# A change to a kernel

A Trainium2 kernel in raw Bass for eight cores. Each change is traced through the code before it is run; then its result is given, and at the end why.

## The inputs

From the reference program:

~~~python
kernel_name = 'mk_perceiver_d1_seqx_r2_bfb7d6'
~~~

The reference program's inputs, by name, type and shape, before any split over the cores:

~~~text
x: float32 [16, 64, 512]
ctx_768: float32 [16, 512, 384]
L0_xattn_Wq: float32 [512, 512]
L0_xattn_bq: float32 [512]
L0_xattn_Wk: float32 [384, 512]
L0_xattn_bk: float32 [512]
L0_xattn_Wv: float32 [384, 512]
L0_xattn_bv: float32 [512]
L0_xattn_Wo: float32 [512, 512]
L0_xattn_bo: float32 [512]
L0_attn_w_qkv: float32 [512, 3072]
L0_attn_w_out: float32 [1024, 512]
L0_attn_b_out: float32 [512]
L0_attn_ln_gamma: float32 [512]
L0_attn_ln_beta: float32 [512]
L0_ffn_W_fc: float32 [2048, 512]
L0_ffn_b_fc: float32 [2048]
L0_ffn_A_fc: float32 [16, 512]
L0_ffn_B_fc: float32 [2048, 16]
L0_ffn_W_proj: float32 [512, 2048]
L0_ffn_b_proj: float32 [512]
L0_ffn_A_proj: float32 [16, 2048]
L0_ffn_B_proj: float32 [512, 16]
~~~

## The kernel

This version passes the check below. Parts that the changes do not touch are left out, as marked.

~~~python
from contextlib import ExitStack
import numpy as np
import concourse.bass as bass
from concourse import mybir
from concourse.alu_op_type import AluOpType as ALU
ACT = mybir.ActivationFunctionType
F32 = mybir.dt.float32
F32R = mybir.dt.float32r
I32 = mybir.dt.int32
X, XY = mybir.AxisListType.X, mybir.AxisListType.XY
CORES = 8
P = 128
DMA = 16
BANK = 512
SBUF_FROM, SBUF_TO = 16512, 229144
B, Q, S, D, C = 2, 64, 512, 512, 384
TOK = B * Q
DC, CC, SC = D // P, C // P, S // P
HEADS, LHEADS, DH = 16, 32, 32
PAIRS = HEADS // 2
INNER = LHEADS * DH
G = INNER // P
F = 2048
FT = F // P
R = 16
LR = 32
# ... lines 27 to 31 left out
VW = DH + 1
# ... lines 33 to 36 left out
NORM_EPS = (1e-5, 1e-5, 1e-6, 1e-5)
PIECES = (4, 5, 0, 1, 2, 3)
class Arena:
    def __init__(self, nc, at, to):
        self.nc, self.at, self.to = nc, at, to
    def place(self, name, shape, dtype=F32):
        size = 4 * int(np.prod(shape[1:]))
        t = self.nc.alloc_sbuf_tensor_at(name, shape, dtype, offset=self.at)
        self.last = self.at
        self.at += -(-size // 32) * 32
        assert self.at <= self.to, (name, self.at, self.to)
        return t
    def over(self, name, shape, dtype):
        return self.nc.alloc_sbuf_tensor_at(name, shape, dtype, offset=self.last)
def perceiver(nc, a, out):
    with ExitStack() as st:
        def sem(name):
            return st.enter_context(nc.semaphore(name))
        pairs = [st.enter_context(nc.psum_tensor(f"banks{i}", [P, 2, BANK], F32)) for i in range(4)]
        keep = Arena(nc, SBUF_FROM, SBUF_TO)
        place = keep.place
# ... lines 58 to 71 stand in the diff
        ctxsum, ctxmean, uniform = place("ctxsum", [P, CC, B]), place("ctxmean", [P, CC, B]), place("uniform", [P, DC, B])
        mean_parts, both_parts = place("mean_parts", [P, CC, 2, B], F32R), place("both_parts", [2 * B, B])
        lowest = place("lowest", [P, 1])
        bounds = [place(f"bounds{i}", [P, 1]) for i in range(2)]
        rawmax = [place(f"rawmax{i}", [P, 1]) for i in range(2)]
        negmax = [place(f"negmax{i}", [P, 1]) for i in range(2)]
# ... lines 78 to 83 left out
        hscale, unscale = place("hscale", [P, 1]), place("unscale", [P, LR])
        no_use = place("no_use", [P, 1])
        aT_raw = place("aT_raw", [P, DC + FT, R])
        mid_at = keep.at
        wq, wo, wqkv = place("wq", [P, DC, D]), place("wo", [P, DC, D]), place("wqkv", [P, 6, DC, BANK])
        mid_to = keep.at
# ... lines 90 to 93 left out
        act_of = Arena(nc, rows_of.at, mid_to)
        xT_high, xT_low = act_of.place("xT_high", [P, DC, TOK], F32R), act_of.place("xT_low", [P, DC, TOK], F32R)
        h_high, h_low = act_of.place("h_high", [P, FT, TOK], F32R), act_of.place("h_low", [P, FT, TOK], F32R)
        aT, b_pj = act_of.place("aT", [P, DC, 2 * R], F32R), act_of.place("b_pj", [3 * LR, D], F32R)
        u_fc, u_pj = act_of.place("u_fc", [3 * LR, TOK], F32R), act_of.place("u_pj", [3 * LR, TOK], F32R)
        u_raw, u_rows = act_of.place("u_raw", [LR, TOK]), act_of.place("u_rows", [P, LR])
        o_rows = act_of.place("o_rows", [P, D])
        bpj_raw = act_of.over("bpj_raw", [3 * LR, D], F32)
        first_pieces = Arena(nc, mid_to - 16 * 1024, mid_to)
        assert act_of.at <= first_pieces.at
        h_rows = first_pieces.place("h_rows", [P, F])
        bfc_raw = first_pieces.over("bfc_raw", [3 * LR, F], F32)
        b_fc = first_pieces.place("b_fc", [3 * LR, F], F32R)
        ffw_at = keep.at
        wfc_raw = place("wfc_raw", [P, DC, F])
        wfc = keep.over("wfc", [P, DC, F], F32R)
        wpj_raw = place("wpj_raw", [P, FT, D + 2 * R])
        wpj = keep.over("wpj", [P, FT, D + 2 * R], F32R)
        early = Arena(nc, ffw_at, keep.at)
        wkh, wk_raw = early.place("wkh", [P, DC, CC, P], F32R), early.place("wk_raw", [P, DC, CC, P])
        wkl = early.over("wkl", [P, DC, CC, P], F32R)
        cth, ctl, ctx_raw = [], [], []
        for b in range(B):
            cth.append(early.place(f"cth{b}", [P, CC, S], F32R))
            ctx_raw.append(early.place(f"ctx_raw{b}", [P, CC, S]))
            ctl.append(early.over(f"ctl{b}", [P, CC, S], F32R))
# ... lines 120 to 122 left out
        work_at = keep.at
        work_to = SBUF_TO
        cross = Arena(nc, work_at, work_to)
        keys[0] = cross.place("keys0", [P, PAIRS, S], F32R)
        vals = [cross.place(f"vals{b}", [P, SC, HEADS, VW]) for b in range(B)]
        at = cross.place("at", [P, DC, B, Q])
        bq_rows = cross.over("bq_rows", [DC, P], F32)
        q_high, q_low = (cross.place(n, [P, PAIRS, B, 2 * Q], F32R) for n in ("q_high", "q_low"))
# ... lines 131 to 136 stand in the diff
        lvals = [latent.place(f"lvals{b}", [P, LHEADS // 2, 2, DH]) for b in range(B)]
        lprobs = latent.place("lprobs", [P, G, 4, Q])
        lprobsT = latent.place("lprobsT", [P, LHEADS // 2, TOK])
        louts = latent.place("louts", [P, G, TOK])
        y_rows = latent.place("y_rows", [P, D])
        U, S_ps, T_ps, O_ps = ([pair[:, i, :] for i in range(2)] for pair in pairs)
        lscore_banks = (pairs[0], pairs[3])
        norm_banks = (O_ps[1], T_ps[0])
        y_banks, y2_banks = (O_ps[0], T_ps[1]), (U[0], U[1])
        wk_loaded, ctx0_loaded = [sem(f"wk_loaded{i}") for i in range(3)], [sem(f"ctx0_loaded{c}") for c in range(CC)]
        ctx1_loaded, wv_loaded, x_loaded, wq_loaded, wo_loaded = (sem(n) for n in ("ctx1_loaded", "wv_loaded", "x_loaded", "wq_loaded", "wo_loaded"))
        cols_loaded, bq_loaded, rows_loaded, rows_copied = sem("cols_loaded"), sem("bq_loaded"), sem("rows_loaded"), sem("rows_copied")
        rest_loaded, rest_seen = [sem(f"rest_loaded{i}") for i in range(RING)], sem("rest_seen")
        wqkv_loaded, wout_loaded = [sem(f"wqkv_loaded{i}") for i in range(6)], sem("wout_loaded")
        wfc_loaded, wpj_loaded = [sem(f"wfc_loaded{i}") for i in range(4)], [sem(f"wpj_loaded{i}") for i in range(4)]
        lora_loaded, bfc_loaded, bpj_loaded, stored = sem("lora_loaded"), sem("bfc_loaded"), sem("bpj_loaded"), sem("stored")
        ident_ready, ones_set, consts_set = sem("ident_ready"), sem("ones_set"), sem("consts_set")
        wk_high, wk_low, ctx_high, ctx_low, wv_high, wv_low = (sem(n) for n in ("wk_high", "wk_low", "ctx_high", "ctx_low", "wv_high", "wv_low"))
        mean_ready = sem("mean_ready")
        half_seen, moments_ready, eps_added, rstd_ready, xn_ready, xn_turned, xnT_ready = sem("half_seen"), sem("moments_ready"), sem("eps_added"), sem("rstd_ready"), sem("xn_ready"), sem("xn_turned"), sem("xnT_ready")
        raw_used, q_ready, q_is_high, q_spread = sem("raw_used"), sem("q_ready"), sem("q_is_high"), sem("q_spread")
        unit_ready, k_high, k_low, v_ready = sem("unit_ready"), sem("k_high"), sem("k_low"), sem("v_ready")
        scores_ready, rawmax_ready, max_ready, exp_done, clamped = (sem(n) for n in ("scores_ready", "rawmax_ready", "max_ready", "exp_done", "clamped"))
        turned, pv_ready, sum_inverted, out_taken = (sem(n) for n in ("turned", "pv_ready", "sum_inverted", "out_taken"))
        probs_copied = sem("probs_copied")
# ... lines 162 to 171 stand in the diff
        a_high, a_low, bfc_high, bpj_high, bfc_low, bpj_low = (sem(n) for n in ("a_high", "a_low", "bfc_high", "bpj_high", "bfc_low", "bpj_low"))
        u_ready, u_step, u_packed, u_summed = (sem(n) for n in ("u_ready", "u_step", "u_packed", "u_summed"))
        xT_is_high, xT_is_low = sem("xT_is_high"), sem("xT_is_low")
        h_ready, gelu_done, h_turned, h_is_high, h_is_low = (sem(n) for n in ("h_ready", "gelu_done", "h_turned", "h_is_high", "h_is_low"))
        hscale_ready, unscale_ready, unscale_turned = sem("hscale_ready"), sem("unscale_ready"), sem("unscale_turned")
        halves_set, half_out, z_ready, o_ready = sem("halves_set"), sem("half_out"), sem("z_ready"), sem("o_ready")
# ... lines 178 to 184 left out
        WK_PARTS = slice(0, 1), slice(1, 2), slice(2, DC)
        def own(e):
            return slice(64 * e, 64 * e + 64)
        def unit_bank(w):
            return (U + S_ps)[w] if w < DC else U[w % 2]
# ... lines 190 to 196 left out
        def output_half(i):
            return slice((1 - i) * D // 2, (2 - i) * D // 2)
# ... lines 199 to 202 left out
        def latent_values(k, b, e):
            to = lvals[b][64 * e:64 * e + 64, 8 * k:8 * k + 8, e, :]
            return to, S_ps[k][64 * b:64 * b + 64, :].rearrange("p (j e d) -> p j e d", j=8, e=2)[:, :, e, :]
        def all_maxima(w):
            return (S_ps[1], S_ps[0])[w][:, 0:P]
        def octet(o):
            return lprobs[:, 4 * (o // 2):4 * (o // 2) + 4, 2 * (o % 2):2 * (o % 2) + 2, :]
        def queries(r):
            return T_ps[1][32 * r:32 * r + 32, :].rearrange("p (c b q) -> p c b q", c=DC, b=B)
# ... lines 212 to 219 left out
        def _(sp):
            for c in range(CC):
                sp.dma_start(ctx_raw[0][:, c, :], a["ctx"][:, 0, c, :]).then_inc(ctx0_loaded[c], DMA)
            sp.dma_start(wk_raw[:, WK_PARTS[1]], a["wk"][:, WK_PARTS[1]]).then_inc(wk_loaded[1], DMA)
            sp.dma_start(col_biases[:], a["col_biases"]).then_inc(cols_loaded, DMA)
            sp.dma_start(bq_rows[:], a["bq"]).then_inc(bq_loaded, DMA)
            sp.dma_start(wk_raw[:, WK_PARTS[2]], a["wk"][:, WK_PARTS[2]]).then_inc(wk_loaded[2], DMA)
# ... lines 227 to 232 stand in the diff
                    sp.wait_ge(*seen(i - RING))
                sp.dma_start(buffer(i)[:], a["rest"][:, i * REST:(i + 1) * REST]).then_inc(rest_loaded[(i + 2) % RING], DMA)
            for piece, last in zip(PIECES, (9, 9, 11, 12, 13, 13)):
                sp.wait_ge(*seen(last))
                sp.dma_start(wqkv[:, piece], a["wqkv"][:, piece]).then_inc(wqkv_loaded[piece], DMA)
                if piece == PIECES[1]:
                    sp.dma_start(wo[:], a["wo"]).then_inc(wo_loaded, DMA)
            sp.dma_start(aT_raw[:], a["aT"]).then_inc(lora_loaded, DMA)
            sp.wait_ge(unit_ready, len(UNITS))
            for i in range(4):
                sp.dma_start(wfc_raw[:, i, :], a["wfc"][:, i, :]).then_inc(wfc_loaded[i], DMA)
            sp.wait_ge(scores_ready, PAIRS)
            sp.dma_start(wout[:], a["wout"]).then_inc(wout_loaded, DMA)
            sp.wait_ge(scores_ready, B * PAIRS)
            sp.wait_ge(uniform_turned, 1)
            for i in range(4):
                sp.dma_start(wpj_raw[:, 4 * i:4 * i + 4, 0:D], a["wpj"][:, 4 * i:4 * i + 4, :]).then_inc(wpj_loaded[i], DMA)
            sp.wait_ge(piece_ready, 2)
            sp.dma_start(bfc_raw[:], a["b_fc"]).then_inc(bfc_loaded, DMA)
            sp.wait_ge(piece_ready, 6)
            sp.dma_start(bpj_raw[:], a["b_pj"]).then_inc(bpj_loaded, DMA)
            for i in range(2):
                sp.wait_ge(o_ready, i + 1)
                cols = output_half(i)
                sp.dma_start(out[:, cols], o_rows[:, cols]).then_inc(stored, DMA)
            sp.wait_ge(stored, 2 * DMA)
        @block.gpsimd
        def _(pool):
            pool.memset(ident[:], 0.0).then_inc(ident_ready, 1)
            pool.wait_ge(ident_ready, 1)
            pool.affine_select(out=ident[:], in_=ident[:], compare_op=ALU.not_equal, fill=1.0, base=0,
                               pattern=[[-1, P]], channel_multiplier=1).then_inc(ident_ready, 1)
            pool.memset(q_high[:].bitcast(F32), 0.0).then_inc(consts_set, 1)
            pool.memset(q_low[:].bitcast(F32), 0.0).then_inc(consts_set, 1)
            pool.memset(power[:], -0.5).then_inc(consts_set, 1)
# ... lines 268 to 273 stand in the diff
                pool.tensor_tensor(rstd[:], variance[:], power[:], ALU.pow).then_inc(rstd_ready, 1)
            invert_deviation(0)
            invert_deviation(1)
            pool.wait_ge(xn_ready, 4)
            pool.wait_ge(pv_ready, B * PAIRS)
            for b in range(B):
                pool.memset(lvals[b][:], 0.0).then_inc(lvals_zeroed, 1)
            pool.wait_ge(rows_copied, 2)
            pool.tensor_tensor(resid[:], resid[:], beta_rows[:], ALU.add).then_inc(beta_added, 1)
            def lnormalise(o):
                pool.wait_ge(lsum_inverted, o + 1)
                pool.tensor_tensor(octet(o), octet(o), rowsum[o % 2][:].unsqueeze(3).to_broadcast((P, 4, 2, Q)), ALU.mult).then_inc(lnormed, 1)
            def fc_whole(i):
                pool.wait_ge(fc_rounded, 2 * i + 2)
                pool.tensor_scalar(wfc[:, i, :], wfc_raw[:, i, :], -MAGIC, 1.0, ALU.add, ALU.mult).then_inc(fc_ready, 1)
# ... lines 289 to 299 left out
            rows = slice(2 * LR, 3 * LR)
            pool.tensor_tensor(b_pj[rows], bpj_raw[rows], b_pj[rows].bitcast(F32), ALU.subtract).then_inc(bpj_low, 1)
        @block.scalar
        def _(act):
            def unit(w):
# ... lines 305 to 309 left out
                else:
                    act.copy(vals[b][:, u, :, 0:DH], unit_bank(w)[:].rearrange("p (h d) -> p h d", h=HEADS)).then_inc(v_ready, 1)
            def take_norm(k):
                for half in range(2):
                    act.wait_ge(xn_turned, 2 * k + half + 1)
                    act.copy(xnT[:, 2 * half:2 * half + 2, :], turned_norm(half)).then_inc(xnT_ready, 1)
            def exponentials(n):
# ... lines 317 to 320 left out
                act.activation(probs[n % 2][:], S_ps[n % 2][:], ACT.Exp, bias=negmax[n % 2][:],
                               accum_out=nansum[:, n:n + 1]).then_inc(exp_done, 1)
            def high_keys_weights(part):
                act.wait_ge(wk_loaded[part], DMA)
                act.copy(wkh[:, WK_PARTS[part]], wk_raw[:, WK_PARTS[part]]).then_inc(wk_high, 1)
            def first_high_context(c):
                act.wait_ge(ctx0_loaded[c], DMA)
                act.activation(cth[0][:, c, :], ctx_raw[0][:, c, :], ACT.Copy, accum_out=ctxsum[:, c, 0:1]).then_inc(ctx_high, 1)
            def high_context(c):
                act.wait_ge(ctx1_loaded, DMA)
                act.activation(cth[1][:, c, :], ctx_raw[1][:, c, :], ACT.Copy, accum_out=ctxsum[:, c, 1:2]).then_inc(ctx_high, 1)
# ... lines 332 to 334 left out
            act.dma_start(resid[:], a["x"]).then_inc(x_loaded, DMA)
# ... lines 336 to 347 left out
            act.copy(wvh[:], wv_raw[:]).then_inc(wv_high, 1)
# ... lines 349 to 356 left out
            for r in (2, 3):
                act.copy(high_queries(r, r ^ 2), high_queries(r, r).bitcast(F32)).then_inc(q_is_high, 1)
            unit(4)
            def copy_turned(n):
# ... lines 361 to 363 left out
                act.copy(probsT[n % 2][:], T_ps[n % 2][:]).then_inc(probs_copied, 1)
            high_context(1)
            unit(5)
            for n in range(B * PAIRS):
                exponentials(n)
                if n in BESIDE:
                    unit(BESIDE[n])
                if n >= 1:
# ... lines 372 to 377 stand in the diff
            take_norm(1)
            act.wait_ge(rows_spread, 2)
            act.copy(beta_rows[:], U[1][:]).then_inc(rows_copied, 1)
            def piece(k):
                act.wait_ge(piece_ready, k + 1)
                i = (0, 2, 1, 3)[k]
                act.copy(qkT[:, 4 * i:4 * i + 4, :], by_chunk((S_ps + T_ps)[k][:])).then_inc(piece_copied, 1)
            def values(k):
                act.wait_ge(piece_ready, 5 + k)
                act.wait_ge(lvals_zeroed, B)
                for b, e in ((0, 0), (0, 1), (1, 0), (1, 1)):
                    to, bank = latent_values(k, b, e)
                    act.copy(to, bank).then_inc(lvals_ready, 1)
# ... lines 391 to 394 left out
            def copy_lturned(o):
                act.wait_ge(lturned, o + 1)
                act.copy(lprobsT[:, 4 * o:4 * o + 4, :], by_chunk(T_ps[o % 2][:])).then_inc(lturned_copied, 1)
            def take_louts(half):
                act.wait_ge(lpv_ready, half + 1)
                act.copy(louts[:, 4 * half:4 * half + 4, :], by_chunk(S_ps[half][:])).then_inc(louts_ready, 1)
            def fc_round(i, halves=(0, 1)):
                cols = slice(halves[0] * F // 2, (halves[-1] + 1) * F // 2)
                act.activation(wfc_raw[:, i, cols], wfc_raw[:, i, cols], ACT.Copy, scale=winv[:, 0:1], bias=MAGIC).then_inc(fc_rounded, len(halves))
# ... lines 404 to 423 left out
            act.copy(aT[:, :, 0:R], aT_raw[:, 0:DC]).then_inc(a_high, 1)
# ... lines 425 to 460 left out
        def _(dve):
            def half_statistics(src, half):
                dve.bn_stats(stats[:, half, :], src).then_inc(half_seen, 1)
            def moments_of_halves(k):
                dve.wait_ge(half_seen, 2 * k + 2)
                dve.bn_aggr(moments[:], stats[:]).then_inc(moments_ready, 1)
                dve.wait_ge(moments_ready, k + 1)
                dve.tensor_scalar(variance[:], moments[:, 1:2], NORM_EPS[k], None, ALU.add).then_inc(eps_added, 1)
            def normalise():
                for half in range(2):
                    cols = slice(half * D // 2, (half + 1) * D // 2)
                    dve.tensor_scalar(xn[:, cols], resid[:, cols], moments[:, 0:1], rstd[:], ALU.subtract, ALU.mult).then_inc(xn_ready, 1)
            def low(dst, raw, high, done):
                dve.tensor_tensor(dst, raw, high.bitcast(F32), ALU.subtract).then_inc(done, 1)
# ... lines 475 to 502 left out
            for half in range(2):
                half_statistics(resid[:, half * D // 2:(half + 1) * D // 2], half)
            first_low_context(0)
            moments_of_halves(0)
# ... lines 507 to 517 left out
            low(wvl[:], wv_raw[:], wvh[:], wv_low)
# ... lines 519 to 525 left out
            def maximum(n):
                dve.wait_ge(scores_ready, n + 1)
                dve.tensor_reduce(rawmax[n % 2][:], S_ps[n % 2][:], X, ALU.max, negate=True).then_inc(rawmax_ready, 1)
# ... lines 529 to 535 left out
            def take_outputs(g):
# ... lines 537 to 542 left out
                dve.tensor_tensor(dst, o[:, :, 0:DH], rsum[:].unsqueeze(2).to_broadcast((P, 4, DH)), ALU.mult).then_inc(out_taken, 1)
            def bias_outputs(g):
                b, half = g // 2, g % 2
                chunks = slice(2 * half, 2 * half + 2)
                dve.wait_ge(outs_turned, g + 1)
                dve.tensor_tensor(at[:, chunks, b, :], U[1 - b][:, half * P:(half + 1) * P].rearrange("p (k q) -> p k q", k=2),
# ... lines 549 to 555 stand in the diff
            low_keys_weights(0)
            for r in range(4):
                split_queries(r, 1)
            for n in range(N):
                if n + 1 < N:
                    maximum(n + 1)
# ... lines 562 to 570 left out
                if n == 0:
                    for c in range(CC):
                        dve.wait_ge(ctx_high, CC + c + 1)
                        low(ctl[1][:, c, :], ctx_raw[1][:, c, :], cth[1][:, c, :], ctx_low)
                if n == 4:
                    dve.tensor_scalar(ctxmean[:], ctxsum[:], 1.0 / S, None, ALU.mult).then_inc(mean_ready, 1)
                    dve.wait_ge(mean_ready, 1)
                    dve.tensor_copy(mean_parts[:, :, 0, :], ctxmean[:]).then_inc(mean_ready, 1)
                    dve.wait_ge(mean_ready, 2)
                    low(mean_parts[:, :, 1, :], ctxmean[:], mean_parts[:, :, 0, :], mean_ready)
                    dve.wait_ge(ident_ready, 2)
# ... lines 582 to 587 stand in the diff
                if n == 14:
                    bias_outputs(0)
                    bias_outputs(1)
                    dve.wait_ge(uniform_turned, 1)
                    dve.tensor_tensor(uniform[:], U[0][:, DC * Q:DC * Q + DC * B].rearrange("p (k b) -> p k b", k=DC), bv.unsqueeze(2).to_broadcast((P, DC, B)), ALU.add).then_inc(uniform_ready, 1)
            dve.wait_ge(exp_done, N)
            dve.wait_ge(rest_seen, RESTS // 2)
            dve.tensor_tensor(isnan[:], nansum[:], nansum[:], ALU.not_equal).then_inc(nan_step, 1)
            dve.wait_ge(nan_step, 1)
            dve.tensor_reduce(anynan[:], isnan[:], X, ALU.max).then_inc(nan_step, 1)
            bias_outputs(2)
            dve.wait_ge(nan_summed, 1)
            dve.wait_ge(uniform_ready, 1)
            dve.wait_ge(at_biased, 3)
            choose(slice(0, 2), slice(0, 2))
            choose(slice(2, 4), slice(0, 1))
# ... lines 604 to 606 left out
            choose(slice(2, 4), slice(1, 2))
            for half in range(2):
                cols = slice(half * D // 2, (half + 1) * D // 2)
                dve.wait_ge(y_ready, half + 1)
                dve.tensor_tensor(resid[:, cols], y_banks[half][:, 0:D // 2], resid[:, cols], ALU.add).then_inc(x_ready, 1)
                dve.wait_ge(x_ready, half + 1)
                half_statistics(resid[:, cols], half)
            moments_of_halves(1)
            dve.wait_ge(rstd_ready, 2)
            normalise()
            def lmaximum(o):
# ... lines 618 to 621 left out
                dve.tensor_tensor(octet(o).rearrange("p g r k -> p r g k"), s, rowmax[o % 2][:].unsqueeze(3).to_broadcast((P, 2, 4, Q)), ALU.subtract).then_inc(shifted, 1)
            def lsum(o):
# ... lines 624 to 626 left out
                dve.tensor_reduce(rowsum[o % 2][:], octet(o), X, ALU.add).then_inc(lsum_ready, 1)
# ... lines 628 to 634 left out
            def fc_last_whole():
                dve.wait_ge(fc_rounded, 8)
                dve.tensor_scalar(wfc[:, 3, :], wfc_raw[:, 3, :], MAGIC, None, ALU.subtract).then_inc(fc_last_ready, 1)
            def pj_whole(i):
                dve.wait_ge(pj_rounded, i + 1)
                dve.tensor_scalar(wpj[:, 4 * i:4 * i + 4, 0:D], wpj_raw[:, 4 * i:4 * i + 4, 0:D], MAGIC, None, ALU.subtract).then_inc(pj_ready, 1)
            def pj_part(i):
                part_max(1, i, wpj_raw[:, 4 * i:4 * i + 4, 0:D], wpj_loaded[i], XY)
            def whole_max(w):
# ... lines 644 to 646 left out
                dve.tensor_scalar(spread_max[:], ident[:], wmax[:, w:w + 1], None, ALU.mult).then_inc(max_spread, 1)
            def scales(w):
# ... lines 649 to 651 left out
                dve.tensor_scalar(wscale[:, w:w + 1], allmax[:, w:w + 1], 1.0 / QMAX, None, ALU.mult).then_inc(scale_step, 1)
# ... lines 653 to 655 left out
                dve.tensor_scalar(wtwice[:, w:w + 1], winv[:, w:w + 1], LORA, None, ALU.mult).then_inc(scale_step, 1)
            def low_rows(k):
                dve.wait_ge(bfc_high, k + 1)
                rows, cols = slice(2 * LR, 3 * LR), slice(k * F // 2, (k + 1) * F // 2)
                low(b_fc[rows, cols], bfc_raw[rows, cols], b_fc[rows, cols], bfc_low)
# ... lines 661 to 670 left out
            lsum(2)
            lsum(3)
            for i in range(3):
                pj_part(i)
            dve.wait_ge(a_high, 2)
            low(aT[:, :, R:2 * R], aT_raw[:, 0:DC], aT[:, :, 0:R], a_low)
# ... lines 677 to 682 stand in the diff
            latent_statistics(0)
            scales(1)
            latent_statistics(1)
            moments_of_halves(2)
            dve.wait_ge(rows_copied, 1)
            for half in range(2):
                cols = slice(half * D // 2, (half + 1) * D // 2)
                dve.scalar_tensor_tensor(y_rows[:, cols], y2_banks[half][:, 0:D // 2], moments[:, 0:1], gamma_rows[:, cols], ALU.subtract, ALU.mult).then_inc(y2_step, 1)
# ... lines 691 to 705 stand in the diff
            dve.wait_ge(rstd_ready, 4)
            dve.tensor_scalar(hscale[:], rstd[:], wscale[:, 0:1], None, ALU.mult).then_inc(hscale_ready, 1)
            dve.tensor_scalar(unscale[:], variance[:].to_broadcast((P, LR)), rstd[:], winv[:, 0:1], ALU.mult, ALU.mult).then_inc(unscale_ready, 1)
            def pack(w, u, bank, rows):
                dve.wait_ge(u_ready, w + 1)
                dve.wait_ge(u_step, 3 * w + 1)
                dve.tensor_scalar(u_raw[0:rows, :], bank[0:rows, 0:TOK], wtwice[0:rows, w:w + 1], None, ALU.mult).then_inc(u_step, 1)
                dve.wait_ge(u_step, 3 * w + 2)
                dve.tensor_copy(u[0:LR, :], u_raw[:]).then_inc(u_step, 1)
                dve.tensor_copy(u[2 * LR:3 * LR, :], u_raw[:]).then_inc(u_packed, 1)
                dve.wait_ge(u_step, 3 * w + 3)
                low(u[LR:2 * LR, :], u_raw[:], u[0:LR, :], u_packed)
            low_rows(0)
            dve.wait_ge(unscale_turned, 1)
            dve.tensor_copy(u_raw[:], T_ps[1][0:LR, 0:TOK]).then_inc(u_step, 1)
            dve.memset(u_rows[:, R:LR], 1.0 / LORA).then_inc(halves_set, 1)
# ... lines 722 to 726 left out
            for k in range(4):
# ... lines 728 to 730 left out
                low(h_low[:, 4 * k:4 * k + 4, :], by_chunk((T_ps + U)[k][:]), h_high[:, 4 * k:4 * k + 4, :], h_is_low)
            dve.wait_ge(u_summed, 1)
            dve.wait_ge(u_packed, 2)
            dve.tensor_reduce(u_rows[:, 0:R], O_ps[0][:, D // 2:D // 2 + 2 * R].rearrange("p (i r) -> p r i", i=2), X, ALU.add).then_inc(u_step, 1)
            dve.wait_ge(bpj_low, 1)
            dve.scalar_tensor_tensor(o_rows[:, output_half(0)], O_ps[0][:, 0:D // 2], wscale[:, 1:2], resid[:, output_half(0)], ALU.mult, ALU.add).then_inc(half_out, 1)
            pack(1, u_pj, S_ps[0], LR)
            dve.wait_ge(half_out, 1)
            for i in range(2):
                cols = output_half(i)
                dve.wait_ge(z_ready, i + 1)
                dve.scalar_tensor_tensor(o_rows[:, cols], (S_ps[1], O_ps[1])[i][:, 0:D // 2], wscale[:, 1:2], (o_rows, resid)[i][:, cols], ALU.mult, ALU.add).then_inc(o_ready, 1)
        @block.tensor
        def _(pe):
            def unit(w):
# ... lines 746 to 752 left out
                else:
                    cols = slice(u * P, (u + 1) * P)
# ... lines 755 to 761 left out
                for k, (l, r) in enumerate(ops):
# ... lines 763 to 768 left out
                    mm = pe.matmul(unit_bank(w)[:], l, r, start=(k == 0), stop=(k == len(ops) - 1))
                mm.then_inc(unit_ready, 1)
            def turn_norm(k):
                for half in range(2):
                    pe.wait_ge(xn_ready, 2 * k + half + 1)
                    for c in range(2):
                        at_c = (2 * half + c) * P
                        mm = pe.transpose(norm_banks[half][:, c * P:(c + 1) * P], xn[:, at_c:at_c + P], ident[:])
                    mm.then_inc(xn_turned, 1)
            def keep_warm(times, bank=S_ps[1]):
                for _ in range(times):
                    pe.matmul(bank[:, 0:P], ones[:], ones[:], start=True, stop=True)
# ... lines 781 to 794 left out
            for m in range(DC):
                for c in range(DC):
                    mm = pe.matmul(T_ps[1][:, m * P:(m + 1) * P], wq[:, c, m * P:(m + 1) * P], xnT[:, c, :], start=False, stop=(m == DC - 1 and c == DC - 1))
# ... lines 798 to 814 left out
            def turn_probs(n):
# ... lines 816 to 818 left out
                for c in range(SC):
                    mm = pe.transpose(T_ps[n % 2][:, c * P:(c + 1) * P], probs[n % 2][:, c * P:(c + 1) * P], ident[:])
                mm.then_inc(turned, 1)
            def weighted_values(n):
                b, j, g = n // PAIRS, n % PAIRS, n // 4
                pe.wait_ge(probs_copied, n + 1)
                pe.wait_ge(v_ready, 4 * b + 4)
                if j % 4 == 0 and g >= 2:
                    pe.wait_ge(out_taken, g - 1)
                for c in range(SC):
                    for e in range(2):
                        head = vals[b][:, c].rearrange("p (g e j) d -> p g j e d", g=2, e=2)[:, j // 4, j % 4, e]
                        mm = pe.matmul(O_ps[g % 2][own(e), (j % 4) * VW:(j % 4 + 1) * VW], probsT[n % 2][:, c * P + e * Q:c * P + (e + 1) * Q], head,
                                       start=(c == 0), stop=(c == SC - 1))
                mm.then_inc(pv_ready, 1)
            def turn_outputs(g):
                b, half = g // 2, g % 2
                pe.wait_ge(out_taken, g + 1)
                pe.transpose(U[1 - b][:, half * P:(half + 1) * P], outs[:, b, half * P:(half + 1) * P], ident[:]).then_inc(outs_turned, 1)
            def uniform_values(c):
                pe.wait_ge(mean_ready, 4)
                pe.wait_ge(*used_up(len(UNITS) - 2))
                for wv in (wvh, wvl):
                    mm = pe.matmul(U[0][0:2 * B, :], mean_parts[:, c].rearrange("p i b -> p (i b)"), wv[:, c, :], start=(c == 0 and wv is wvh), stop=(c == CC - 1 and wv is wvl))
                if c == CC - 1:
                    mm.then_inc(uniform_summed, 1)
            def turn_uniform():
                pe.wait_ge(uniform_copied, 1)
                for k in range(DC):
                    mm = pe.matmul(U[0][:, DC * Q + k * B:DC * Q + (k + 1) * B], uniform_rows[:, k * P:(k + 1) * P], both_parts[:], start=True, stop=True)
                mm.then_inc(uniform_turned, 1)
            def project_attention(half, chunks):
                for k in chunks:
                    mm = pe.matmul(y_banks[half][:, 0:D // 2], at[:, k].rearrange("p b q -> p (b q)"), wo[:, k, half * D // 2:(half + 1) * D // 2], start=False, stop=(k == DC - 1))
                    if k == DC - 1:
                        mm.then_inc(y_ready, 1)
            N = B * PAIRS
            scores(0)
            unit(5)
            for n in range(N):
                if n + 1 < N:
# ... lines 860 to 864 left out
                if n >= 2:
                    weighted_values(n - 2)
                if n == 11:
                    for c in range(CC):
                        uniform_values(c)
                if n == 13:
                    pe.wait_ge(*used_up(len(UNITS) - 1))
                    turn_outputs(0)
# ... lines 873 to 891 stand in the diff
            turn_outputs(3)
            project_attention(1, range(0, 2))
# ... lines 894 to 901 stand in the diff
            def piece(k):
                pe.wait_ge(wqkv_loaded[PIECES[k]], DMA)
                for m in range(4):
                    for c in range(DC):
                        if k == 0 and m == 0 and c % 2 == 0:
                            pe.wait_ge(xnT_ready, 2 + c // 2 + 1)
                        mm = pe.matmul((S_ps + T_ps)[k][:, m * P:(m + 1) * P], wqkv[:, PIECES[k], c, m * P:(m + 1) * P], xnT[:, c, :], start=(c == 0), stop=(c == DC - 1))
                    if m == 3:
                        mm.then_inc(piece_ready, 1)
            def values(k, beside=None):
                pe.wait_ge(wqkv_loaded[PIECES[4 + k]], DMA)
                pe.wait_ge(piece_copied, k + 1)
                for c in range(DC):
                    mm = pe.matmul(S_ps[k][:], xnT[:, c, :], wqkv[:, PIECES[4 + k], c, :], start=(c == 0), stop=(c == DC - 1))
                    if c == DC - 1:
                        mm.then_inc(piece_ready, 1)
                    if beside is not None and c == 1:
                        lscores(beside)
            def lscores(half):
# ... lines 921 to 926 left out
                for pair in range(2):
                    for g in range(4 * half, 4 * half + 4):
                        for i in range(2):
                            rows = slice(32 * (2 * pair + i), 32 * (2 * pair + i) + 32)
                            for b in range(B):
                                toks = slice(b * Q, (b + 1) * Q)
                                mm = pe.matmul(lscore_banks[pair][64 * b:64 * b + 64, i, g * Q:(g + 1) * Q], qkT[rows, g, toks], qkT[rows, G + g, toks], start=True, stop=True)
                    mm.then_inc(lscores_ready, 1)
            def turn_maxima(w):
                pe.wait_ge(max_spread, w + 1)
                pe.matmul(all_maxima(w), ones[:], spread_max[:], start=True, stop=True).then_inc(allmax_turned, 1)
            def turn_lprobs(o):
# ... lines 939 to 941 left out
                for i in range(4):
                    mm = pe.transpose(T_ps[o % 2][:, i * P:(i + 1) * P], octet(o)[:, i].rearrange("p r k -> p (r k)"), ident[:])
                mm.then_inc(lturned, 1)
            def lweighted(k):
                pe.wait_ge(lturned_copied, 2 * k + 2)
                pe.wait_ge(lvals_ready, 4 * k + 4)
                for i in range(4):
                    for b in range(B):
                        for o in (2 * k, 2 * k + 1):
                            pair = (4 * (4 * k + i) + 2 * (o % 2)) // 2
                            dst = S_ps[k][64 * (o % 2):64 * (o % 2) + 64, i * TOK + b * Q:i * TOK + (b + 1) * Q]
                            mm = pe.matmul(dst, lvals[b][:, pair].rearrange("p e d -> p (e d)"), lprobsT[:, 4 * o + i, b * Q:(b + 1) * Q], start=True, stop=True)
                mm.then_inc(lpv_ready, 1)
            def project_latents(chunks, halves=(0, 1)):
                for half in halves:
                    cols = slice(half * D // 2, (half + 1) * D // 2)
# ... lines 958 to 964 stand in the diff
                        if g % 4 == 0:
                            pe.wait_ge(louts_ready, g // 4 + 1)
                        if half == 1 and g == G - 2:
                            turn_maxima(1)
                        mm = pe.matmul(y2_banks[half][:, 0:D // 2], louts[:, g, :], wout[:, g, cols], start=False, stop=(g == G - 1))
                        if g == G - 1:
                            mm.then_inc(y2_ready, 1)
# ... lines 972 to 988 left out
            keep_warm(17)
            turn_norm(2)
            keep_warm(2)
            def hidden(k):
                for n, part, in_parts in ((0, xT_high, xT_is_high), (1, xT_low, xT_is_low)):
                    for c in range(DC):
                        if k == 2 and c == 0 and n == 0:
                            pe.wait_ge(allmax_ready, 2)
                        if k == 0 and c < 3:
                            pe.wait_ge(fc_ready, c + 1)
                        if k == 0 and c == 3:
                            pe.wait_ge(fc_last_ready, 1)
                        if k == 0:
                            pe.wait_ge(in_parts, c // 2 + 1)
                        pe.matmul((U + S_ps)[k][:], part[:, c, :], wfc[:, c, k * BANK:(k + 1) * BANK], start=(c == 0 and n == 0), stop=False)
            def add_lora(k):
# ... lines 1005 to 1007 left out
                pe.matmul((U + S_ps)[k][:], u_fc[:], b_fc[:, k * BANK:(k + 1) * BANK], start=False, stop=True).then_inc(h_ready, 1)
            def turn_hidden(k):
                pe.wait_ge(gelu_done, k + 1)
                for i in range(4):
                    f = 4 * k + i
                    mm = pe.transpose((T_ps + U)[k][:, i * P:(i + 1) * P], h_rows[:, f * P:(f + 1) * P], ident[:])
                mm.then_inc(h_turned, 1)
            def project(k, half, chunks=range(4)):
                cols = slice(D // 2, D + 2 * R) if half == 0 else slice(0, D // 2)
                pe.wait_ge(pj_ready, k + 1)
                pe.wait_ge(h_is_low, k + 1)
                for f in (4 * k + i for i in chunks):
                    for n, part in enumerate((h_high, h_low)):
                        mm = pe.matmul(O_ps[half][:, 0:cols.stop - cols.start], part[:, f, :], wpj[:, f, cols], start=(f == 0 and n == 0), stop=(half == 0 and f == FT - 1 and n == 1))
                if half == 0 and f == FT - 1:
                    mm.then_inc(u_summed, 1)
            def output_lora(half):
# ... lines 1025 to 1041 stand in the diff
            add_lora(3)
            turn_hidden(1)
            project(0, 0)
            turn_hidden(2)
            project(1, 0)
            turn_hidden(3)
            project(2, 0)
# ... lines 1049 to 1053 left out
            pe.transpose(S_ps[0][0:LR, 0:TOK], u_rows[:], ident[:]).then_inc(u_ready, 1)
# ... lines 1055 to 1061 left out
SHAPES = {
# ... lines 1063 to 1065 left out
    "aT": (P, DC + FT, R), "b_fc": (3 * LR, F), "b_pj": (3 * LR, D),
}
def chunks(w):
    return np.ascontiguousarray(w.reshape(-1, P, w.shape[1]).transpose(1, 0, 2))
def by_unit(w):
    return np.ascontiguousarray(w.reshape(CC, P, DC, P).transpose(1, 2, 0, 3))
def by_pair_group(v):
    return v.reshape(2, 4, 2, DH, *v.shape[1:]).swapaxes(1, 2).reshape(v.shape)
# ... lines 1074 to 1078 left out
def three_times(rows):
    padded = np.zeros((3, LR, rows.shape[1]), rows.dtype)
    padded[:, :len(rows)] = rows
    return padded.reshape(3 * LR, -1)
# ... lines 1083 to 1119 left out
~~~

## The check

Each version is built for the chip and then run in the instruction-level simulator with its race detector on. The run must end, and the outputs must be finite and agree with the reference within bounds. A version can fail by a data race, a semaphore race, a deadlock, NaN or inf, wrong values, a read of memory that it has not written, or a refusal by the build. The simulator fills memory that was never written with NaN and refuses most reads of bytes that still belong to an earlier tile.

## Change 1, to the kernel above

~~~diff
--- before.py
+++ after.py
@@ -58,14 +58,17 @@
         resid = place("resid", [P, D])
         ident = place("ident", [P, P])
         ones = place("ones", [P, P])
+        ones_r = keep.over("ones_r", [P, P], F32R)
         xn = place("xn", [P, D])
         outs = keep.over("outs", [P, B, D // 2], F32)
         xnT = place("xnT", [P, DC, TOK])
         row_biases = place("row_biases", [P, D])
-        bout_row, bo_row, gamma_row, beta_row = (row_biases[LR * i:LR * i + 1, :] for i in range(4))
+        rows_low = keep.over("rows_low", [P, D], F32R)
+        BOUT, BO, GAMMA, BETA = range(4)
         col_biases = place("col_biases", [P, 3, DC])
         bk, bv = (col_biases[:, i, :] for i in (1, 2))
         variance, power = place("variance", [P, 1]), place("power", [P, 1])
+        row_sum, row_mean, square_sum = (place(n, [P, 1]) for n in ("row_sum", "row_mean", "square_sum"))
         stats, moments, rstd = place("stats", [P, 2, 6]), place("moments", [P, 2]), place("rstd", [P, 1])
         nansum = place("nansum", [P, NANS])
         isnan, anynan = place("isnan", [P, NANS]), place("anynan", [P, 1])
@@ -131,6 +134,7 @@
         probs = [cross.place(f"probs{i}", [P, S]) for i in range(2)]
         probsT = [cross.place(f"probsT{i}", [P, S]) for i in range(2)]
         wv_raw = cross.place("wv_raw", [P, CC, D])
+        rows_high = cross.over("rows_high", [P, D], F32R)
         latent = Arena(nc, work_at, work_to)
         wout = latent.place("wout", [P, G, D])
         qkT = latent.place("qkT", [P, 2 * G, TOK])
@@ -162,10 +166,11 @@
         nan_step, nan_summed = sem("nan_step"), sem("nan_summed")
         uniform_summed, uniform_copied, uniform_turned, uniform_ready, outs_turned, at_biased, at_ready = (sem(n) for n in ("uniform_summed", "uniform_copied", "uniform_turned", "uniform_ready", "outs_turned", "at_biased", "at_ready"))
         y_ready, x_ready, beta_added, rows_spread = sem("y_ready"), sem("x_ready"), sem("beta_added"), sem("rows_spread")
+        rows_zeroed, rows_are_high, rows_are_low = (sem(n) for n in ("rows_zeroed", "rows_are_high", "rows_are_low"))
         piece_ready, piece_copied, lvals_zeroed, lvals_ready = (sem(n) for n in ("piece_ready", "piece_copied", "lvals_zeroed", "lvals_ready"))
         lscores_ready, lmax_ready, shifted, lexp_done = (sem(n) for n in ("lscores_ready", "lmax_ready", "shifted", "lexp_done"))
         lsum_ready, lsum_inverted, lnormed, lturned, lturned_copied, lpv_ready, louts_ready = (sem(n) for n in ("lsum_ready", "lsum_inverted", "lnormed", "lturned", "lturned_copied", "lpv_ready", "louts_ready"))
-        y2_ready, y2_step = sem("y2_ready"), sem("y2_step")
+        y2_ready, y2_step, mean2_ready, squared = sem("y2_ready"), sem("y2_step"), sem("mean2_ready"), sem("squared")
         part_seen, wmax_ready, max_spread, allmax_turned, allmax_ready, scale_step = (sem(n) for n in ("part_seen", "wmax_ready", "max_spread", "allmax_turned", "allmax_ready", "scale_step"))
         fc_rounded, fc_ready, pj_ready = sem("fc_rounded"), sem("fc_ready"), sem("pj_ready")
         fc_last_ready, pj_rounded = sem("fc_last_ready"), sem("pj_rounded")
@@ -227,6 +232,7 @@
             sp.dma_start(wq[:], a["wq"]).then_inc(wq_loaded, DMA)
             sp.dma_start(wv_raw[:], a["wv"]).then_inc(wv_loaded, DMA)
             sp.dma_start(ctx_raw[1][:], a["ctx"][:, 1]).then_inc(ctx1_loaded, DMA)
+            sp.wait_ge(rows_zeroed, 1)
             sp.dma_start(row_biases[0:P:LR, :], a["rows"]).then_inc(rows_loaded, DMA)
             for i in range(RESTS):
                 if i >= RING:
@@ -268,6 +274,7 @@
             pool.memset(lowest[:], -CLAMP).then_inc(consts_set, 1)
             for b in range(B):
                 pool.memset(vals[b][:, :, :, DH:VW], 1.0).then_inc(consts_set, 1)
+            pool.memset(row_biases[:], 0.0).then_inc(rows_zeroed, 1)
             pool.wait_ge(consts_set, 6)
             def invert_deviation(k):
                 pool.wait_ge(eps_added, k + 1)
@@ -372,6 +379,9 @@
                     copy_turned(n - 1)
                 if n == 0:
                     high_context(2)
+                if n == 11:
+                    act.wait_ge(rows_loaded, DMA)
+                    act.copy(rows_high[:], row_biases[:]).then_inc(rows_are_high, 1)
             copy_turned(B * PAIRS - 1)
             act.wait_ge(rows_spread, 1)
             act.copy(gamma_rows[:], U[0][:]).then_inc(rows_copied, 1)
@@ -549,7 +559,7 @@
                                   bv[:, chunks].unsqueeze(2).to_broadcast((P, 2, Q)), ALU.add).then_inc(at_biased, 1)
             def choose(chunks, batches):
                 shape = (P, chunks.stop - chunks.start, batches.stop - batches.start, Q)
-                dve.copy_predicated(at[:, chunks, batches], T_ps[0][:, 0:1].bitcast(I32).unsqueeze(1).unsqueeze(2).to_broadcast(shape),
+                dve.copy_predicated(at[:, chunks, batches], S_ps[0][:, 0:1].bitcast(I32).unsqueeze(1).unsqueeze(2).to_broadcast(shape),
                                     uniform[:, chunks, batches].unsqueeze(3).to_broadcast(shape)).then_inc(at_ready, 1)
             N = B * PAIRS
             maximum(0)
@@ -582,6 +592,9 @@
                     dve.tensor_tensor(both_parts[:], ident[0:2 * B, 0:B], ident[0:2 * B, B:2 * B], ALU.add).then_inc(mean_ready, 1)
                 if n % 4 == 2 and n > 4:
                     take_outputs(n // 4 - 1)
+                if n == 12:
+                    dve.wait_ge(rows_are_high, 1)
+                    low(rows_low[:], row_biases[:], rows_high[:], rows_are_low)
                 if n == 13:
                     dve.wait_ge(uniform_summed, 1)
                     dve.tensor_copy(uniform_rows[:], U[0][0:2 * B, :]).then_inc(uniform_copied, 1)
@@ -677,6 +690,7 @@
             low(wpj[:, :, D + R:D + 2 * R], aT_raw[:, DC:], wpj[:, :, D:D + R], a_low)
             pj_part(3)
             whole_max(1)
+            fc_last_whole()
             def latent_statistics(half):
                 dve.wait_ge(y2_ready, half + 1)
                 half_statistics(y2_banks[half][:, 0:D // 2], half)
@@ -691,15 +705,17 @@
             dve.wait_ge(y2_step, 2)
             dve.wait_ge(rstd_ready, 3)
             dve.wait_ge(beta_added, 1)
-            dve.scalar_tensor_tensor(resid[:], y_rows[:], rstd[:], resid[:], ALU.mult, ALU.add).then_inc(x_ready, 1)
+            dve.scalar_tensor_tensor(resid[:], y_rows[:], rstd[:], resid[:], ALU.mult, ALU.add, accum_out=row_sum[:]).then_inc(x_ready, 1)
             dve.wait_ge(x_ready, 3)
-            for half in range(2):
-                half_statistics(resid[:, half * D // 2:(half + 1) * D // 2], half)
-            moments_of_halves(3)
+            dve.tensor_scalar(row_mean[:], row_sum[:], 1.0 / D, None, ALU.mult).then_inc(mean2_ready, 1)
+            dve.wait_ge(mean2_ready, 1)
             for half in range(2):
                 cols = slice(half * D // 2, (half + 1) * D // 2)
-                dve.tensor_scalar(xn[:, cols], resid[:, cols], moments[:, 0:1], None, ALU.subtract).then_inc(xn_ready, 1)
-            fc_last_whole()
+                dve.tensor_scalar(xn[:, cols], resid[:, cols], row_mean[:], None, ALU.subtract).then_inc(xn_ready, 1)
+            dve.wait_ge(xn_ready, 6)
+            dve.scalar_tensor_tensor(y_rows[:], xn[:], 1.0, xn[:], ALU.mult, ALU.mult, accum_out=square_sum[:]).then_inc(squared, 1)
+            dve.wait_ge(squared, 1)
+            dve.tensor_scalar(variance[:], square_sum[:], 1.0 / D, NORM_EPS[3], ALU.mult, ALU.add).then_inc(eps_added, 1)
             for half in range(2):
                 dve.wait_ge(xT_is_high, half + 1)
                 low(xT_low[:, 2 * half:2 * half + 2, :], turned_norm(half), xT_high[:, 2 * half:2 * half + 2, :], xT_is_low)
@@ -873,19 +889,21 @@
                     turn_outputs(1)
                 if n == 14:
                     turn_uniform()
-            def add_bias(half):
-                pe.matmul(y_banks[half][:, 0:D // 2], ones[LR:LR + 1, :], bo_row[:, half * D // 2:(half + 1) * D // 2], start=True, stop=False)
-            keep_warm(2, S_ps[0])
+            def spread_row(i, to, cols, stop):
+                row = slice(LR * i, LR * i + 1)
+                for n, part in enumerate((rows_high, rows_low)):
+                    mm = pe.matmul(to, ones_r[row, :], part[row, cols], start=(n == 0), stop=(stop and n == 1))
+                return mm
             turn_probs(N - 1)
-            weighted_values(N - 2)
+            pe.wait_ge(nan_step, 2)
+            pe.matmul(S_ps[0][:, 0:1], ones[:], anynan[:], start=True, stop=True).then_inc(nan_summed, 1)
             pe.wait_ge(uniform_ready, 1)
             turn_outputs(2)
-            pe.wait_ge(rows_loaded, DMA)
-            add_bias(0)
-            pe.wait_ge(nan_step, 2)
-            pe.matmul(T_ps[0][:, 0:1], ones[:], anynan[:], start=True, stop=True).then_inc(nan_summed, 1)
+            weighted_values(N - 2)
+            pe.wait_ge(rows_are_low, 1)
+            spread_row(BO, y_banks[0][:, 0:D // 2], slice(0, D // 2), False)
             weighted_values(N - 1)
-            add_bias(1)
+            spread_row(BO, y_banks[1][:, 0:D // 2], slice(D // 2, D), False)
             pe.wait_ge(wo_loaded, DMA)
             pe.wait_ge(at_ready, 2)
             project_attention(0, range(0, 2))
@@ -894,8 +912,8 @@
             pe.wait_ge(at_ready, 3)
             project_attention(0, range(2, 4))
             project_attention(1, range(2, 4))
-            for i, row in enumerate((gamma_row, beta_row)):
-                pe.matmul(U[i][:], ones[LR * (2 + i):LR * (2 + i) + 1, :], row, start=True, stop=True).then_inc(rows_spread, 1)
+            for i, row in enumerate((GAMMA, BETA)):
+                spread_row(row, U[i][:], slice(0, D), True).then_inc(rows_spread, 1)
             keep_warm(4)
             turn_norm(1)
             keep_warm(2)
@@ -958,7 +976,7 @@
                     for g in chunks:
                         if g == 0:
                             pe.wait_ge(shifted, 4)
-                            pe.matmul(y2_banks[half][:, 0:D // 2], ones[0:1, :], bout_row[:, cols], start=True, stop=False)
+                            spread_row(BOUT, y2_banks[half][:, 0:D // 2], cols, False)
                             pe.wait_ge(wout_loaded, DMA)
                             if half == 0:
                                 keep_warm(4, O_ps[0])
@@ -1025,17 +1043,17 @@
                 bank = (S_ps[1], O_ps[1])[half]
                 pe.matmul(bank[:, 0:D // 2], u_pj[:], b_pj[:, output_half(half)], start=(half == 0), stop=True).then_inc(z_ready, 1)
             hidden(0)
-            pe.wait_ge(unscale_ready, 1)
-            pe.transpose(T_ps[1][0:LR, 0:TOK], unscale[:], ident[:]).then_inc(unscale_turned, 1)
             pe.wait_ge(a_low, 2)
             parts = [(aT[:, c, 0:R], x[:, c, :]) for x in (xT_high, xT_low) for c in range(DC)] + [(aT[:, c, R:2 * R], xT_high[:, c, :]) for c in range(DC)]
             for n, (low_rank, x) in enumerate(parts):
                 mm = pe.matmul(O_ps[0][0:R, 0:TOK], low_rank, x, start=(n == 0), stop=(n == len(parts) - 1))
             mm.then_inc(u_ready, 1)
             hidden(1)
+            pe.wait_ge(unscale_ready, 1)
+            pe.transpose(T_ps[1][0:LR, 0:TOK], unscale[:], ident[:]).then_inc(unscale_turned, 1)
+            hidden(2)
             add_lora(0)
             add_lora(1)
-            hidden(2)
             add_lora(2)
             turn_hidden(0)
             hidden(3)
~~~

### Trace

1. The hunks.
- Allocation: `ones_r` (F32R) over `ones`, `rows_low` (F32R) over `row_biases`, and three new [P,1] words.
- `rows_high` over `wv_raw`.
- Semaphores `rows_zeroed`, `rows_are_high`, `rows_are_low`, `mean2_ready`, `squared`.
- SP waits for `rows_zeroed` before the rows DMA. Pool zeroes `row_biases`.
- ACT copies `rows_high` at n=11. DVE forms `rows_low` at n=12.
- `choose` reads its mask from S_ps[0] instead of T_ps[0].
- `fc_last_whole()` moves up. Norm 3 uses sums from `accum_out` instead of bn_stats.
- PE: `spread_row` replaces the fp32 bias matmuls, the NaN matmul goes to S_ps[0] and moves earlier, and the unscale transpose and `hidden(2)` are reordered.

2. Aliases. `over` takes `self.last`. `ones` directly precedes `ones_r`, and `row_biases` directly precedes `rows_low`, so shapes and addresses agree. Keep grows by 96 bytes; the total cannot be formed because placing lines are left out.

3. Is `rows_high` overwritten before its last use (BOUT, in `project_latents`)? Cross offsets: keys0 16384, vals 16896, at 2048, q_high and q_low 16384, probs 4096, probsT 4096, which puts `wv_raw` at 59904. `rows_high` takes 2048 bytes, up to 61952. Latent: wout 16384, qkT 8192, lvals 8192, lprobs 8192, lprobsT 8192, louts 4096, y_rows 2048, ending at 55296. The latent arena stops 4608 bytes below it, so the rows survive.

4. Is `wv_raw` still being read when ACT writes `rows_high`? Its readers are the ACT copy to `wvh`, earlier on ACT, and the DVE `low(wvl...)`, issued before the DVE loop. ACT at n=11 follows `exponentials(11)`, whose bias derives from DVE maxima issued after that subtraction on a FIFO engine. Ordered.

5. Row chain. `pool.memset(row_biases[:], 0.0)` increments `rows_zeroed`; SP waits 1, then DMAs rows 0, 32, 64 and 96; ACT waits `rows_loaded` 16 and copies all partitions; DVE waits `rows_are_high` 1 and subtracts into the same addresses; PE waits `rows_are_low` 1. Every byte is written before it is read. The subtraction is in place with identical patterns, so no element is lost. No printed Pool wait ahead of the memset depends on SP's later work. `consts_set` still reaches 4+2=6, since the new memset has its own semaphore.

6. Can the wait at DVE n=12 close a cycle? ACT n=11 needs maxima of index 11, `exponentials(11)` and `copy_turned(10)`. The maximum for 11 is issued at DVE n=10. PE's turn of probabilities 10 needs `clamped` 11, from DVE n=10; `weighted_values(8)` needs `out_taken` 1, given at DVE n=6; `uniform_values` needs `mean_ready` 4, from n=4. None needs DVE n=12. `maximum(13)`, issued before the wait, uses scores 13, which need earlier exponentials and keys, none of them from DVE n=12. No cycle appears in the printed lines.

7. `spread_row`. Operands are `ones_r[row, :]`, [1,128], and `part[row, cols]`, [1,256] or [1,512], both F32R and both starting at the same quadrant partition 0, 32, 64 or 96. Output is at most one bank. The first has start=True, the second accumulates; high plus low restores the bias. `ones_r` is never written under its own name: the bytes come from whatever fills `ones`, whose line is left out, and 1.0 has no bits to round. `ones` is already a stationary operand on PE in `keep_warm`, whose calls in the loops' preamble are not all printed. Could the build require an F32R producer? `q_high`, an F32R tensor, is partly filled by `pool.memset(q_high[:].bitcast(F32), 0.0)`, so an F32 fill is present among such operands. That lowers the suspicion without wholly closing it; the Trainium skill does not say.

8. Banks for BO. y_banks[0] is O_ps[0], last read by `take_outputs(2)`; `turn_outputs(2)` has waited `out_taken` 3. y_banks[1] is T_ps[1]; `weighted_values(15)` waited `probs_copied` 16, so ACT has read it. A start clears the accumulate bits of the whole bank on the 32-partition quadrants it writes (the Trainium skill's PSUM page), and no other group is open in either bank then.

9. NaN matmul into S_ps[0]. The last readers are `maximum(14)` and `exponentials(14)`; `nan_step` 2 follows DVE's `wait_ge(exp_done, N)`, so both are finished. Afterwards, does PE overwrite the mask before `choose` reads it? `keep_warm` defaults to S_ps[1]. `piece(0)` writes S_ps[0], but PE has waited `at_ready` 3, which counts all three choose instructions. Mask safe, and no same-bank collision.

10. Does PE's earlier `nan_step` wait deadlock? DVE must finish n=14: `take_outputs(2)` needs values up to 11, `outs_turned` 2 comes at PE n=13, and `uniform_turned` at PE n=14. Then `exp_done` 16 comes from ACT, which does not need `weighted_values(14)`. `bias_outputs(2)` needs `turn_outputs(2)`, issued after the wait but without needing that bias. It progresses.

11. `fc_last_whole()` earlier: it waits `fc_rounded` 8. ACT's calls to `fc_round` are left out. Weight 0's scale precedes this place if the hidden calls follow the w=0, then w=1 order; an ACT rounding of piece 3 behind something needing `scales(1)` would deadlock, but no printed line shows that. The read and in-place write of `wfc[:, 3]` remain guarded by the same wait, and PE's reader by `fc_last_ready`.

12. Norm 3. `accum_out=row_sum` comes with the instruction that raises `x_ready` to 3; `row_mean` waits that; the subtraction waits `mean2_ready`; squaring waits `xn_ready` 6 (2+2+2); variance waits `squared`. The Trainium skill warns that DVE order alone leaves a read-after-write unsafe; each link has a wait. Variance is sum of centred squares over 512 plus eps, which equals what bn_aggr and the eps add gave. `eps_added` becomes 4, what `invert_deviation(3)` needs. Pool's earlier read of `variance` ended before `rstd_ready` 3. `y_rows` is overwritten after its reader raised `x_ready`. Whether the accumulation adds when op1 is mult is not stated; a sum is the natural reading.

13. Tail of PE. `hidden(2)` writes S_ps[0] ahead of `add_lora(0)`. The last reader there is the maximum of w=1; `pe.wait_ge(allmax_ready, 2)` guards it, and `take_louts(0)` is covered by `louts_ready`. The transpose to T_ps[1] still precedes `add_lora(0)`, so DVE's `unscale_turned` wait is met without needing packed u. `u_ready` now comes earlier, and DVE's `pack` also waits `u_step`. `turn_hidden(1)` reuses T_ps[1] after GELU of k=1, itself behind the packed u and hence behind DVE's read.

14. Weighing. No printed line yields a fault. Remaining doubts are the F32R alias of `ones`, the hidden ACT order before `fc_rounded` 8, and the 96 bytes. The riskiest new access is the long-lived `rows_high`, closed by offsets 59904 against 55296; next the S_ps[0] mask, closed by `pe.wait_ge(at_ready, 3)`. The forecast is a pass.

Verdict before the run: it passes the check (chance of passing: 79 in 100).

### Result

The version read memory that it had not written, or went out of bounds.

~~~text
RuntimeError: Attempt to read data for sbuf tensor ones_r_52 (id: 9) accessed memory that's potentially conflicting with
  - ones_51 (line 44, 
~~~

## Trying a fix

The message is cut after its first conflicting tensor. It says that a read of `ones_r_52` met bytes belonging to `ones_51`; line 44 is attached to `ones_51`. The change places `ones_r` with `keep.over` on the bytes of `ones` and no printed line writes it. `spread_row` then reads `ones_r[row, :]`, first for `BO`, while `ones` still owns the bytes. Step 7 noticed the missing write but weighed only the F32R producer. Writing `ones_r` there would instead break the later reads of `ones` in `turn_maxima` and `keep_warm`. A repair needs F32R ones in bytes of their own. The `wv_raw` space holds 6144 bytes and `rows_high` takes 2048, so 512 more fit without growing an arena. The other new aliases, `rows_high` and `rows_low`, are written before they are read.

~~~diff
--- before.py
+++ after.py
@@ -59,5 +59,4 @@
         ident = place("ident", [P, P])
         ones = place("ones", [P, P])
-        ones_r = keep.over("ones_r", [P, P], F32R)
         xn = place("xn", [P, D])
         outs = keep.over("outs", [P, B, D // 2], F32)
@@ -135,5 +134,5 @@
         probsT = [cross.place(f"probsT{i}", [P, S]) for i in range(2)]
         wv_raw = cross.place("wv_raw", [P, CC, D])
-        rows_high = cross.over("rows_high", [P, D], F32R)
+        rows_high = cross.over("rows_high", [P, D + P], F32R)
         latent = Arena(nc, work_at, work_to)
         wout = latent.place("wout", [P, G, D])
@@ -382,5 +381,6 @@
                 if n == 11:
                     act.wait_ge(rows_loaded, DMA)
-                    act.copy(rows_high[:], row_biases[:]).then_inc(rows_are_high, 1)
+                    act.copy(rows_high[:, 0:D], row_biases[:]).then_inc(rows_are_high, 1)
+                    act.activation(rows_high[:, D:D + P], row_biases[:, 0:P], ACT.Copy, scale=0.0, bias=1.0).then_inc(rows_are_high, 1)
             copy_turned(B * PAIRS - 1)
             act.wait_ge(rows_spread, 1)
@@ -594,6 +594,6 @@
                     take_outputs(n // 4 - 1)
                 if n == 12:
-                    dve.wait_ge(rows_are_high, 1)
-                    low(rows_low[:], row_biases[:], rows_high[:], rows_are_low)
+                    dve.wait_ge(rows_are_high, 2)
+                    low(rows_low[:], row_biases[:], rows_high[:, 0:D], rows_are_low)
                 if n == 13:
                     dve.wait_ge(uniform_summed, 1)
@@ -893,5 +893,5 @@
                 row = slice(LR * i, LR * i + 1)
                 for n, part in enumerate((rows_high, rows_low)):
-                    mm = pe.matmul(to, ones_r[row, :], part[row, cols], start=(n == 0), stop=(stop and n == 1))
+                    mm = pe.matmul(to, rows_high[row, D:D + P], part[row, cols], start=(n == 0), stop=(stop and n == 1))
                 return mm
             turn_probs(N - 1)
~~~

The ones are now written as F32R under the name PE reads, from finite `row_biases` times 0 plus 1. DVE waits for 2 increments before `rows_low` overwrites the source, and PE's `rows_are_low` wait covers both ACT writes. `rows_high` ends at 62464, inside `wv_raw`, which ends at 66048, and above the latent end of 55296. Remaining risks are the immediate scale and bias of the Copy, and a second fault hidden in the new norm or the PE reordering. Chance of passing: 77 in 100.

The patched version passed the check.

The pass confirms that the F32R ones, now written by ACT into the tail of `rows_high`, cure the refused read; the patched version was not run on a chip. PE reads the value 1.0 either way, so the patch satisfies the checker's rule and is not shown to change a result on a chip. It takes 512 more bytes inside `wv_raw`, and DVE waits for one more ACT write. "A repair needs F32R ones in bytes of their own" was not shown: a `bitcast` view, as printed for `q_high`, would keep one owner.

## Why change 1 failed

The deciding rule stands in the check's text: most reads, under a second name, of bytes that still belong to an earlier tile are refused. Before the change, the bias matmuls read `ones` under its own name.

On a chip both names address the same bytes, and 1.0 loses nothing in a narrower format. Only the checker objects; no chip run shows it.

The trace in hindsight. Step 7 assumed that shared bytes suffice once it had found that `ones_r` is not written under its own name, and asked only whether the build wants an F32R producer. Its comparison with `q_high` points the other way: `q_high[:].bitcast(F32)` is a view of one tensor, whereas `over` calls `alloc_sbuf_tensor_at` and makes a second. Other printed uses of `over` show the pattern that it lacked: `wfc`, `ctl` and `wpj` have printed writers through the new name.

Step 14 listed "the F32R alias of `ones`" as a doubt and still forecast a pass. Its "No printed line yields a fault" was false: the printed `over` and the printed read in `spread_row`, with no write through that name, are the fault.

Step 2's "shapes and addresses agree" was true but settled no ownership. Its 96 bytes is right for three words padded to 32. Step 3's sums recount correctly: 59904 against 55296, 4608 apart. Step 12's accumulation doubt is not settled by the failing run; the patched version passes with that code untouched.

To carry over. When a change lays a second tensor over an existing address, whether for another dtype or for reuse of the space, find a write through the new name before its first read. If the old bytes are meant to be reused, a bitcast view of one tensor keeps a single owner.
